# A change to a kernel

A Trainium2 kernel in Tile. Each change is traced through the code before it is run; then its result is given, and at the end why.

## The inputs

From the reference program:

~~~python
kernel_name = 'mk_gnn_resnorm_d1_gnn_r8_6c7342'
_drawn_inputs = setup_inputs
def setup_inputs(seed: int=0):
    np.random.seed(seed)
    _w = jnp.asarray
    def _rec_inputs():
        import jax
        import jax.numpy as jnp
        _gk = jax.random.key(seed)
        x = -0.0005121 + 1.001 * jax.random.normal(jax.random.fold_in(_gk, 1), (12500, 64), jnp.float32)
        _s = jax.random.randint(jax.random.fold_in(_gk, 2), (100000,), 0, 12500, jnp.int32)
        _d = jax.random.randint(jax.random.fold_in(_gk, 3), (100000,), 0, 12500, jnp.int32)
        _loop = jnp.arange(12500, dtype=jnp.int32)
        src = jnp.concatenate([_s, _d, _loop])
        dst = jnp.concatenate([_d, _s, _loop])
        _o = jnp.argsort(dst, stable=True)
        src = src[_o]
        dst = dst[_o]
        edge_attr_32 = 0.000216709 + 1.00012 * jax.random.normal(jax.random.fold_in(_gk, 12), (212500, 32), jnp.float32)
        return (x, src, dst, edge_attr_32)
    x, src, dst, edge_attr_32 = _rec_inputs()
    def _L0_gnn_setup():
        import jax, jax.numpy as jnp
        import numpy as np
        N_NODES = 6250
        N_EDGES = 100000
        D_NODE = 64
        D_EDGE = 32
        D_HID = 128
        def _mlp(x, W1, b1, W2, b2):
            return jax.nn.relu(x @ W1 + b1) @ W2 + b2
        key = jax.random.key(seed)
        ks = jax.random.split(key, 12)
        inp = {'nodes': jax.random.normal(ks[0], (N_NODES, D_NODE), dtype=jnp.float32), 'row': jax.random.randint(ks[1], (N_EDGES,), 0, N_NODES, dtype=jnp.int32), 'col': jax.random.randint(ks[2], (N_EDGES,), 0, N_NODES, dtype=jnp.int32), 'edge_features': jax.random.normal(ks[3], (N_EDGES, D_EDGE), dtype=jnp.float32)}
        d_in_msg = 2 * D_NODE + D_EDGE
        inp['mW1'] = jax.random.normal(ks[4], (d_in_msg, D_HID), dtype=jnp.float32) / np.sqrt(d_in_msg)
        inp['mb1'] = jnp.zeros((D_HID,), dtype=jnp.float32)
        inp['mW2'] = jax.random.normal(ks[5], (D_HID, D_NODE), dtype=jnp.float32) / np.sqrt(D_HID)
        inp['mb2'] = jnp.zeros((D_NODE,), dtype=jnp.float32)
        d_in_upd = 2 * D_NODE
        inp['uW1'] = jax.random.normal(ks[6], (d_in_upd, D_HID), dtype=jnp.float32) / np.sqrt(d_in_upd)
        inp['ub1'] = jnp.zeros((D_HID,), dtype=jnp.float32)
        inp['uW2'] = jax.random.normal(ks[7], (D_HID, D_NODE), dtype=jnp.float32) / np.sqrt(D_HID)
        inp['ub2'] = jnp.zeros((D_NODE,), dtype=jnp.float32)
        return inp
    _L0_gnn_all = _L0_gnn_setup()
    _L0_gnn_in = {k: v for k, v in _L0_gnn_all.items() if k in ('mW1', 'mb1', 'mW2', 'mb2', 'uW1', 'ub1', 'uW2', 'ub2')}
    del _L0_gnn_all
    return {'x': x, 'src': src, 'dst': dst, 'edge_attr_32': edge_attr_32, 'L0_gnn_mW1': _L0_gnn_in['mW1'], 'L0_gnn_mb1': _L0_gnn_in['mb1'], 'L0_gnn_mW2': _L0_gnn_in['mW2'], 'L0_gnn_mb2': _L0_gnn_in['mb2'], 'L0_gnn_uW1': _L0_gnn_in['uW1'], 'L0_gnn_ub1': _L0_gnn_in['ub1'], 'L0_gnn_uW2': _L0_gnn_in['uW2'], 'L0_gnn_ub2': _L0_gnn_in['ub2']}
def setup_inputs(seed=0):
    import zlib
    import numpy as np
    out = dict(_drawn_inputs(seed))
    spreads = {'L0_gnn_mb1': (0.0, 0.1),
     'L0_gnn_mb2': (0.0, 0.1),
     'L0_gnn_ub1': (0.0, 0.437),
     'L0_gnn_ub2': (0.0, 0.358)}
    factors = {}
    for name, (base, spread) in spreads.items():
        noise = np.random.default_rng([zlib.crc32(name.encode()), seed]).standard_normal(out[name].shape)
        drawn = base * np.exp(spread * noise) if base else spread * noise
        out[name] = jnp.asarray(drawn.astype(out[name].dtype))
    for name, factor in factors.items():
        out[name] = (out[name] * factor).astype(out[name].dtype)
    return out
~~~

## The kernel

This version passes the check below. Parts that the changes do not touch are left out, as marked.

~~~python
from contextlib import ExitStack
import numpy as np
import concourse.bass as bass
import concourse.tile as tile
from concourse import mybir
from concourse.masks import make_identity
from concourse._compat import with_exitstack
F32 = mybir.dt.float32
BF16 = mybir.dt.bfloat16
I32 = mybir.dt.int32
AF = mybir.ActivationFunctionType
ALU = mybir.AluOpType
ET = mybir.EngineType
PSUM = bass.MemoryType.PSUM
DRAM = bass.MemoryType.DRAM
P = 128
N = 12500
E = 212500
D = 64
DE = 32
H = 128
EPS = 1e-5
W = 32
# ... lines 24 to 55 stand in the diff
@with_exitstack
def ordered(ctx: ExitStack, tc: tile.TileContext, a, ok):
    nc = tc.nc
    x, out = a["x"], a["out"]
    const = ctx.enter_context(tc.tile_pool(name="const", bufs=1))
# ... lines 61 to 157 stand in the diff
    nc.scalar.dma_start(b2, a["mb2"][:, None])
    u1s = const.tile([D, H], F32, name="u1s")
    nc.scalar.dma_start(u1s, a["uW1"][D:, :])
    ux = const.tile([D + 1, H], F32, name="ux")
    nc.scalar.dma_start(ux[1 : D + 1, :], a["uW1"][:D, :])
    ub1 = const.tile([H, 1], F32, name="ub1")
# ... lines 164 to 172 stand in the diff
    wc = const.tile([H, H], F32, name="wc")
# ... lines 174 to 225 stand in the diff
        return t, c, sum(tiles_of(g))
    def window(g):
        if g >= G:
            return
        if g % SB == 0:
            n = min(SB, G - g)
            _, v = nc.values_load_multi_w_load_instructions(
                start_i[0:1, g : g + n], engines=[ET.SP, ET.DVE], min_val=0, max_val=N - 1,
                skip_runtime_bounds_check_because="they were clamped to the nodes on the chip",
            )
# ... lines 236 to 253 stand in the diff
        pre = prp.tile([P, TG, H], F32, name="pre")
# ... lines 255 to 282 stand in the diff
        nc.vector.tensor_tensor(agg[:, at], sg[:, :W], agg[:, at], ALU.add)
        nc.vector.tensor_tensor(xc[0:1, at], sg[0:1, W:], xc[0:1, at], ALU.add)
    def update(base, p, n):
        rows, q = slice(base, base + p * n), p * n
        def load():
            xin = up.tile([P, 4, D], F32, name="xin")
            nc.sync.dma_start(xin[:p, :n], x[rows, :].rearrange("(p n) d -> p n d", p=p))
            return xin
        def first(xin):
            u_ps = ups.tile([H, CH], F32, name="u_ps")
            nc.tensor.matmul(u_ps[:, :q], wc, agg[:, rows], start=True, stop=False)
# ... lines 294 to 307 stand in the diff
            mv = up.tile([P, 4, nc.vector.BN_AGGR_DIM], F32, name="mv")
            for k in range(n):
                nc.vector.bn_stats(stats[:p, k], y[:p, k])
                nc.vector.bn_aggr(mv[:p, k], stats[:p, k])
            rstd = up.tile([P, 4], F32, name="rstd")
            nc.scalar.activation(rstd[:p, :n], mv[:p, :n, 1], AF.Sqrt, bias=eps[:p])
            return y, mv, rstd
        def third(ymr):
            y, mv, rstd = ymr
            nc.vector.reciprocal(rstd[:p, :n], rstd[:p, :n])
            o = up.tile([P, 4, D], F32, name="o")
            for k in range(n):
                nc.vector.tensor_scalar(
                    o[:p, k], y[:p, k], mv[:p, k, 0:1], rstd[:p, k : k + 1],
                    ALU.subtract, ALU.mult,
# ... lines 323 to 329 stand in the diff
        if not now and waiting and waiting[0][0] <= g:
            steps = waiting.pop(0)[1]
            now = [steps[0](), *steps[1:]]
        elif now:
            got = now[1](now[0])
# ... lines 335 to 352 stand in the diff
            step_update(g - 2)
            add(g - 2, sg)
    while now or waiting:
        step_update(G)
R = 4
FULL = E // (P * R)
TAIL = E - FULL * R * P
LOAD = 8
NEAR = 3
ROWS = (N + P + P - 1) // P * P
SUMS = H + 1
CHUNKS = [(c * P * R, P, R) for c in range(N // (P * R))]
REST = N - len(CHUNKS) * P * R
CHUNKS.append((N - REST, REST // 2, 2))
assert REST % 2 == 0 and REST // 2 <= P and 0 < TAIL < P
@with_exitstack
def unordered(ctx: ExitStack, tc: tile.TileContext, a):
    nc = tc.nc
    x, out, src, dst = a["x"], a["out"], a["src"], a["dst_cols"]
    mW1, mb1, uW1 = a["mW1"], a["mb1"], a["uW1"]
    const = ctx.enter_context(tc.tile_pool(name="zconst", bufs=1))
    dram = ctx.enter_context(tc.tile_pool(name="zdram", bufs=1, space=DRAM))
    NF = FULL * R
    src_sb = const.tile([P, NF + 1], I32, name="zsrc_sb")
    nc.sync.dma_start(src_sb, src)
    dst_sb = const.tile([P, NF + 1], I32, name="zdst_sb")
    nc.scalar.dma_start(dst_sb, dst[:, : NF + 1])
    w1ab = const.tile([D + 1, 2, H], F32, name="w1ab")
    nc.sync.dma_start(w1ab[:D], mW1[0 : 2 * D, :].rearrange("(s k) h -> k s h", s=2))
    nc.vector.memset(w1ab[D : D + 1, 0, :], 0.0)
    nc.sync.dma_start(w1ab[D : D + 1, 1, :], mb1[None, :])
    w1c = const.tile([DE, H], F32, name="w1c")
    nc.sync.dma_start(w1c, mW1[2 * D :, :])
    w2 = const.tile([H, D], F32, name="w2")
    nc.sync.dma_start(w2, a["mW2"])
    b2 = const.tile([1, D], F32, name="zb2")
    nc.sync.dma_start(b2, a["mb2"][None, :])
    u1 = const.tile([D, 2, H], F32, name="u1")
    nc.sync.dma_start(u1, uW1.rearrange("(s k) h -> k s h", s=2))
    u1b = const.tile([H, 1], F32, name="u1b")
    nc.sync.dma_start(u1b, a["ub1"][:, None])
    u2 = const.tile([H, D], F32, name="zu2")
    nc.sync.dma_start(u2, a["uW2"])
    u2b = const.tile([1, D], F32, name="zu2b")
    nc.sync.dma_start(u2b, a["ub2"][None, :])
    xT_sb = const.tile([D + 1, N], F32, name="xT_sb")
    nc.vector.memset(xT_sb[D : D + 1, :], 1.0)
    nc.scalar.dma_start(xT_sb[:D, :], a["xT"])
    ident = const.tile([P, P], F32, name="zident")
    make_identity(nc, ident)
    ones = const.tile([P, P], F32, name="zones")
    nc.vector.memset(ones, 1.0)
    eps = const.tile([P, 1], F32, name="zeps")
    nc.vector.memset(eps, EPS)
    before = const.tile([P, P], F32, name="before")
    nc.gpsimd.affine_select(
        before, ones, pattern=[[-1, P]], base=0, channel_multiplier=1,
        compare_op=ALU.is_gt, fill=0.0,
    )
    spare = const.tile([P, 1], F32, name="spare")
    nc.gpsimd.iota(spare, pattern=[[0, 1]], base=N, channel_multiplier=1,
                   allow_small_or_imprecise_dtypes=True)
    dst_f = const.tile([P, NF + 1], F32, name="zdst_f")
    away = const.tile([P, NF + 1], F32, name="away")
    nc.vector.tensor_copy(dst_f, dst_sb)
    nc.vector.tensor_scalar(away, dst_f, -1.0, spare, ALU.mult, ALU.add)
    tables = [dram.tile([ROWS, SUMS], F32, name=f"sums{r}") for r in range(R)]
    per = ROWS // P
    part = per // 3
    assert part * 3 == per
    with tc.tile_pool(name="zero", bufs=1) as zp:
        zero = zp.tile([P, part * SUMS], F32, name="zzero")
        nc.vector.memset(zero, 0.0)
        for t in tables:
            flat = t.rearrange("(p a) w -> p (a w)", p=P)
            for k in range(3):
                nc.sync.dma_start(flat[:, k * part * SUMS : (k + 1) * part * SUMS], zero)
    by_src = dram.tile([N, H], F32, name="by_src")
    by_dst = dram.tile([N, H], F32, name="zby_dst")
    with tc.tile_pool(name="nodes", bufs=3) as np_, tc.tile_pool(
        name="znodes_ps", bufs=2, space=PSUM
    ) as nps:
        for base, p, n in CHUNKS:
            s = np_.tile([P, R, H], F32, name="za")
            d = np_.tile([P, R, H], F32, name="zb")
            ps = nps.tile([P, R, 2, H], F32, name="zps")
            for k in range(n):
                nc.tensor.matmul(
                    ps[:p, k].rearrange("p s h -> p (s h)"), xT_sb[:, base + k : base + p * n : n],
                    w1ab.rearrange("k s h -> k (s h)"), start=True, stop=True,
                )
            nc.vector.tensor_copy(s[:p, :n], ps[:p, :n, 0, :])
            nc.scalar.activation(d[:p, :n], ps[:p, :n, 1, :], AF.Copy)
            rows = slice(base, base + p * n)
            nc.sync.dma_start(by_src[rows, :].rearrange("(p n) h -> p n h", p=p), s[:p, :n])
            nc.scalar.dma_start(by_dst[rows, :].rearrange("(p n) h -> p n h", p=p), d[:p, :n])
    with tc.tile_pool(name="zef", bufs=3) as efp, tc.tile_pool(
        name="zgather", bufs=NEAR + 2
    ) as gp, tc.tile_pool(name="zedge", bufs=3) as ep, tc.tile_pool(
        name="zedge_ps", bufs=2, space=PSUM
    ) as eps_:
        ef_tiles = {}
        gathered = {}
        span = LOAD * R * P
        def load(b):
            c0, c1 = b * span, min(E, (b + 1) * span)
            if c0 < c1:
                t = efp.tile([DE, span], F32, name="ef_t")
                nc.sync.dma_start(t[:, : c1 - c0], a["efT"][:, c0:c1])
# ... lines 462 to 464 left out
        def gather(g):
            m, p = tiles(g)
            s = gp.tile([P, R, H], F32, name="zs")
            d = gp.tile([P, R, H], F32, name="zd")
            for j in range(m):
                t = g * R + j
                for o, table, idx in ((s, by_src, src_sb), (d, by_dst, dst_sb)):
                    nc.gpsimd.indirect_dma_start(
                        out=o[:p, j, :], out_offset=None, in_=table[:, :],
                        in_offset=bass.IndirectOffsetOnAxis(ap=idx[:p, t : t + 1], axis=0),
                    )
            gathered[g] = s, d
        def edges(g):
            m, p = tiles(g)
            t0 = g * R
            row = eps_.tile([P, R, P], F32, name="row")
            same = ep.tile([P, R, P], F32, name="same")
            sums = ep.tile([P, R, SUMS], F32, name="sums")
            earlier = ep.tile([P, R], F32, name="earlier")
            unused = ep.tile([P, P], F32, name="unused")
            rows_to = ep.tile([P, R], I32, name="rows_to")
            go = ep.tile([P, R], F32, name="go")
            for j in range(m):
                nc.tensor.transpose(
                    row[:p, j, :p], dst_f[:p, t0 + j : t0 + j + 1].to_broadcast([p, p]),
                    ident[:p, :p],
                )
            for j in range(m):
                col = dst_f[:p, t0 + j : t0 + j + 1]
                nc.vector.scalar_tensor_tensor(
                    same[:p, j, :p], row[:p, j, :p], col, ones[:p, :p],
                    op0=ALU.is_equal, op1=ALU.mult, accum_out=sums[:p, j, H:SUMS],
                )
                nc.vector.scalar_tensor_tensor(
                    unused[:p, :p], row[:p, j, :p], col, before[:p, :p],
                    op0=ALU.is_equal, op1=ALU.mult, accum_out=earlier[:p, j : j + 1],
                )
            nc.vector.scalar_tensor_tensor(
                go[:p, :m], earlier[:p, :m], 0.0, away[:p, t0 : t0 + m],
                op0=ALU.is_gt, op1=ALU.mult,
            )
            nc.vector.tensor_tensor(rows_to[:p, :m], go[:p, :m], dst_f[:p, t0 : t0 + m], ALU.add)
# ... lines 507 to 511 left out
            s, d = gathered.pop(g)
            pre = ep.tile([P, R, H], F32, name="zpre")
            nc.vector.tensor_tensor(pre[:p, :m], hp[:p, :m], s[:p, :m], ALU.add)
            nc.vector.tensor_tensor(pre[:p, :m], pre[:p, :m], d[:p, :m], ALU.add)
            h = ep.tile([P, R, H], F32, name="zh")
            nc.scalar.activation(h[:p, :m], pre[:p, :m], AF.Relu)
# ... lines 518 to 520 left out
            nc.scalar.activation(sums[:p, :m, :H], sp[:p, :m], AF.Copy)
            for j in range(m):
                nc.gpsimd.indirect_dma_start(
                    out=tables[j][:, :],
                    out_offset=bass.IndirectOffsetOnAxis(ap=rows_to[:p, j : j + 1], axis=0),
                    in_=sums[:p, j, :], in_offset=None, compute_op=ALU.add,
# ... lines 527 to 529 left out
        for g in range(NEAR):
            gather(g)
        for g in range(FULL + 1):
            if g % LOAD == 0:
                load(g // LOAD + 2)
            if g + NEAR <= FULL:
                gather(g + NEAR)
            edges(g)
    with tc.tile_pool(name="zupd", bufs=2) as up, tc.tile_pool(
        name="zupd_in", bufs=2
    ) as ip, tc.tile_pool(name="zupd_ps", bufs=2, space=PSUM) as ups, tc.tile_pool(
        name="zupd_ps1", bufs=1, space=PSUM
    ) as ups1:
        for base, p, n in CHUNKS:
            rows = slice(base, base + p * n)
            q = p * n
            tab = ip.tile([P, R, R, SUMS], F32, name="tab")
            for r in range(R):
                eng = nc.sync if r % 2 else nc.scalar
                eng.dma_start(
                    tab[:p, r, :n], tables[r][rows, :].rearrange("(p n) w -> p n w", p=p)
                )
            xin = ip.tile([P, R, D], F32, name="zxin")
            nc.sync.dma_start(xin[:p, :n], x[rows, :].rearrange("(p n) d -> p n d", p=p))
            nc.vector.tensor_tensor(tab[:p, 0, :n], tab[:p, 0, :n], tab[:p, 1, :n], ALU.add)
            nc.vector.tensor_tensor(tab[:p, 2, :n], tab[:p, 2, :n], tab[:p, 3, :n], ALU.add)
            nc.vector.tensor_tensor(tab[:p, 0, :n], tab[:p, 0, :n], tab[:p, 2, :n], ALU.add)
            hT_ps = ups.tile([H, P * R], F32, name="hT_ps")
            cT_ps = ups1.tile([1, P * R], F32, name="cT_ps")
            for k in range(n):
                nc.tensor.transpose(hT_ps[:, k * p : (k + 1) * p], tab[:p, 0, k, :H], ident[:p, :p])
                nc.tensor.transpose(cT_ps[:, k * p : (k + 1) * p], tab[:p, 0, k, H:SUMS],
                                    ident[:p, :p])
            hT = up.tile([H, P * R], F32, name="hT")
            nc.scalar.activation(hT[:, :q], hT_ps[:, :q], AF.Copy)
            cT = up.tile([1, P * R], F32, name="cT")
            nc.vector.tensor_copy(cT[:, :q], cT_ps[:, :q])
            ag_ps = ups1.tile([D, P * R], F32, name="ag_ps")
            nc.tensor.matmul(ag_ps[:, :q], w2, hT[:, :q], start=True, stop=False)
            nc.tensor.matmul(ag_ps[:, :q], b2, cT[:, :q], start=False, stop=True)
            ag = up.tile([D, P * R], F32, name="ag")
            nc.vector.tensor_copy(ag[:, :q], ag_ps[:, :q])
            xk = up.tile([D, P * R], F32, name="xk")
            for k in range(n):
                nc.vector.tensor_copy(xk[:, k * p : (k + 1) * p],
                                      xT_sb[:D, base + k : base + q : n])
            u_ps = ups.tile([H, P * R], F32, name="zu_ps")
            nc.tensor.matmul(u_ps[:, :q], u1[:, 0, :], xk[:, :q], start=True, stop=False)
            nc.tensor.matmul(u_ps[:, :q], u1[:, 1, :], ag[:, :q], start=False, stop=True)
            u = up.tile([H, P * R], F32, name="zu")
            nc.scalar.activation(u[:, :q], u_ps[:, :q], AF.Relu, bias=u1b)
            o_ps = ups.tile([P, R, D], F32, name="o_ps")
            for k in range(n):
                nc.tensor.matmul(o_ps[:p, k], u[:, k * p : (k + 1) * p], u2,
                                 start=True, stop=False)
                nc.tensor.matmul(o_ps[:p, k], ones[:1, :p], u2b, start=False, stop=True)
            y = up.tile([P, R, D], F32, name="zy")
            nc.vector.tensor_tensor(y[:p, :n], o_ps[:p, :n], xin[:p, :n], ALU.add)
            stats = up.tile([P, R, nc.vector.BN_STATS_DIM], F32, name="zstats")
            mv = up.tile([P, R, nc.vector.BN_AGGR_DIM], F32, name="zmv")
            for k in range(n):
                nc.vector.bn_stats(stats[:p, k], y[:p, k])
                nc.vector.bn_aggr(mv[:p, k], stats[:p, k])
            rstd = up.tile([P, R], F32, name="zrstd")
            nc.scalar.activation(rstd[:p, :n], mv[:p, :n, 1], AF.Sqrt, bias=eps[:p])
            nc.vector.reciprocal(rstd[:p, :n], rstd[:p, :n])
            o = up.tile([P, R, D], F32, name="zo")
            for k in range(n):
                nc.vector.tensor_scalar(
                    o[:p, k], y[:p, k], mv[:p, k, 0:1], rstd[:p, k : k + 1],
                    ALU.subtract, ALU.mult,
                )
            nc.sync.dma_start(out[rows, :].rearrange("(p n) d -> p n d", p=p), o[:p, :n])
@with_exitstack
def gnn_layer(ctx: ExitStack, tc: tile.TileContext, a):
    nc = tc.nc
    flag = ctx.enter_context(tc.tile_pool(name="flag", bufs=1))
    ok = flag.tile([1, 1], I32, name="ok")
    with tc.manual_schedule():
        ordered(tc, a, ok)
    good = nc.values_load(ok[0:1, 0:1], min_val=0, max_val=1,
                          skip_runtime_bounds_check_because="a comparison's result")
    with tc.If(good == 0):
        with tc.manual_schedule():
            unordered(tc, a)
def kernel(**inputs):
    import concourse.bacc as bacc
    from concourse.bass_utils import run_bass_kernel_spmd
    v = {k.removeprefix("L0_gnn_"): np.asarray(a) for k, a in inputs.items()}
    x, ef = v["x"], v["edge_attr_32"]
    def padded(d, n, fill):
        return np.concatenate([d, np.full(n - len(d), fill, d.dtype)])
    arrays = {
# ... lines 623 to 629 stand in the diff
        "mW2T": v["mW2"].T,
    }
    for k in ("mW1", "mb1", "mW2", "mb2", "uW1", "ub1", "uW2", "ub2"):
        arrays[k] = v[k]
    nc = bacc.Bacc("TRN2", target_bir_lowering=False, num_devices=1)
    given, args = {}, {}
    for k, a in arrays.items():
        given[f"in_{k}"] = a = np.ascontiguousarray(a)
        args[k] = nc.dram_tensor(f"in_{k}", a.shape, mybir.dt.from_np(a.dtype),
                                 kind="ExternalInput").ap()
    args["out"] = nc.dram_tensor("out", (N, D), F32, kind="ExternalOutput").ap()
    with tile.TileContext(nc) as tc:
        gnn_layer(tc, args)
    r = run_bass_kernel_spmd(nc, [given], core_ids=[0])
    return r.results[0]["out"]
~~~

## The check

Each version is built for the chip and then run in the instruction-level simulator with its race detector on. The run must end, and the outputs must be finite and agree with the reference within bounds. A version can fail by a data race, a semaphore race, a deadlock, NaN or inf, wrong values, a read of memory that it has not written, or a refusal by the build. The simulator fills memory that was never written with NaN and refuses most reads of bytes that still belong to an earlier tile. Tile gives a tile its slot at its first write; tiles of one tag take their slots in the order in which the code first writes them, while other ready work may be reordered; a deadlock over slots is found when the kernel is built. The race detector takes semaphore waits and drains, with what follows from them, as order. Queue order serves between TensorE's matmuls and transposes, except in the row-tile case below; on another engine it does not order a compute instruction's write after an earlier compute instruction's read, whatever the distance. It also counts as data races, when nothing orders them, two engines on one PSUM bank and 32-partition quadrant, reads included; two matmuls from different row tiles of one tiling mode into one bank and quadrant; and two Pool instructions in which different Q7 cores both read or both write the same 16 partitions, the cores being counted from each operand's start partition. A wait on an engine's compute instruction covers its earlier compute instructions. Most reads of SBUF or PSUM bytes last written under another tensor's name are refused, padding included.

## Change 1, to the kernel above

~~~diff
--- before.py
+++ after.py
@@ -24,32 +24,26 @@
 TG = 3
 GE = TG * P
 G = (E + GE - 1) // GE
-GB = (G + P - 1) // P
 SB = 4
-AHEAD = 12
+AHEAD = 16
+NEXT = 4
 NT = (E + P - 1) // P
 NP = N + 44
 CH = 512
 def tiles_of(g):
     n = min(GE, E - g * GE)
     return [min(P, n - j * P) for j in range((n + P - 1) // P)]
-def runs(sizes):
-    if len(set(sizes)) == 1:
-        return [(0, len(sizes), sizes[0])]
-    return [(j, 1, p) for j, p in enumerate(sizes)]
 def plan():
     import math
-    ends = [c * CH for c in range(1, N // CH + 1)] + [N]
-    chunks, b, g = [], 0, 0
-    for e in ends:
-        while g < G:
-            q = min(1.0, g * GE / E)
-            margin = 6.0 * math.sqrt((E - N) * q * (1 - q)) * N / E + 6
-            if g * GE * N / E - margin >= e:
-                break
-            g += 1
+    def node(g, sign):
+        q = min(1.0, g * GE / E)
+        return g * GE * N / E + sign * (6.0 * math.sqrt((E - N) * q * (1 - q)) * N / E + 6)
+    chunks, b = [], 0
+    for e in [c * CH for c in range(1, N // CH + 1)] + [N]:
+        opens = next((g for g in range(G) if node(g, 1) + W >= b), G)
+        closes = next((g for g in range(G) if node(g, -1) >= e), G)
         n = e - b
-        chunks.append((b, P, n // P, g) if n % P == 0 else (b, n // 2, 2, g))
+        chunks.append((b, *((P, n // P) if n % P == 0 else (n // 2, 2)), opens, closes))
         b = e
     return chunks
 PLAN = plan()
@@ -61,97 +55,100 @@
     dram = ctx.enter_context(tc.tile_pool(name="dram", bufs=1, space=DRAM))
     gp = ctx.enter_context(tc.tile_pool(name="gather", bufs=AHEAD + 2))
     stp = ctx.enter_context(tc.tile_pool(name="st", bufs=3))
-    bp = ctx.enter_context(tc.tile_pool(name="bout", bufs=3))
+    bp = ctx.enter_context(tc.tile_pool(name="bout", bufs=2))
+    iop = ctx.enter_context(tc.tile_pool(name="iota_ps", bufs=1, space=PSUM))
+    ups = ctx.enter_context(tc.tile_pool(name="upd_ps", bufs=1, space=PSUM))
     early = ctx.enter_context(ExitStack())
     temp = early.enter_context(tc.tile_pool(name="temp", bufs=1))
-    ones = const.tile([P, P], F32, name="ones")
-    nc.vector.memset(ones, 1.0)
-    xc = const.tile([D + 1, NP], F32, name="xc")
-    nc.sync.dma_start(xc[0:1, :].rearrange("o (p n) -> o p n", p=P), ones[:, : NP // P])
-    w1 = const.tile([D + 1, 2, H], F32, name="w1")
-    nc.vector.memset(w1[0:1, 0, :], 0.0)
-    nc.scalar.dma_start(w1[1 : D + 1], a["mW1"][0 : 2 * D, :].rearrange("(s k) h -> k s h", s=2))
-    nc.scalar.dma_start(w1[0:1, 1, :], a["mb1"][None, :])
-    step = 2048
-    for i, c0 in enumerate(range(0, N, step)):
-        c1 = min(N, c0 + step)
-        (nc.scalar, nc.sync)[i % 2].dma_start(xc[1 : D + 1, c0:c1], a["xT"][:, c0:c1])
     src_sb = const.tile([P, NT], I32, name="src_sb")
-    nc.sync.dma_start(src_sb, a["src"])
-    NW = 8
-    wm = [const.tile([2 * DE, H], F32, name=f"wm{i}") for i in range(NW)]
-    for t in wm:
-        nc.scalar.dma_start(t[DE:, :], a["mW1"][2 * D :, :])
+    first = AHEAD * TG
+    nc.sync.dma_start(src_sb[:, :first], a["src"][:, :first])
+    gathered = {}
+    def gather(g):
+        s = gp.tile([P, TG, W + D], F32, name="s")
+        for j, p in enumerate(tiles_of(g)):
+            t = g * TG + j
+            nc.gpsimd.indirect_dma_start(
+                out=s[:p, j, W:], out_offset=None, in_=x[:, :],
+                in_offset=bass.IndirectOffsetOnAxis(ap=src_sb[:p, t : t + 1], axis=0),
+            )
+        gathered[g] = s
     iota_i = const.tile([P, W], F32, name="iota_i")
     nc.gpsimd.iota(iota_i, pattern=[[1, W]], base=0, channel_multiplier=0,
                    allow_small_or_imprecise_dtypes=True)
-    place = const.tile([W, 1], F32, name="place")
-    nc.gpsimd.iota(place, pattern=[[0, 1]], base=0, channel_multiplier=1,
-                   allow_small_or_imprecise_dtypes=True)
     ident = const.tile([P, P], F32, name="ident")
     make_identity(nc, ident)
-    ident_b = const.tile([P, P], BF16, name="ident_b")
-    nc.vector.tensor_copy(ident_b, ident)
+    for g in range(AHEAD):
+        gather(g)
+    ones = const.tile([P, P], F32, name="ones")
+    nc.vector.memset(ones, 1.0)
     eps = const.tile([P, 1], F32, name="eps")
     nc.vector.memset(eps, EPS)
-    by_src = dram.tile([N, H], F32, name="by_src")
-    by_dst = dram.tile([N + W, H], F32, name="by_dst")
     zero = const.tile([W, H], F32, name="zero")
     nc.vector.memset(zero, 0.0)
-    nps = early.enter_context(tc.tile_pool(name="nodes_ps", bufs=4, space=PSUM))
-    def table(s, to):
-        for i, (base, p, n, _) in enumerate(PLAN):
-            ps = nps.tile([P, 4, H], F32, name="ps")
-            for k in range(n):
-                nc.tensor.matmul(ps[:p, k], xc[:, base + k : base + p * n : n], w1[:, s, :],
-                                 start=True, stop=True)
-            t = bp.tile([P, 4, H], F32, name="t")
-            if i % 2:
-                nc.vector.tensor_copy(t[:p, :n], ps[:p, :n])
-            else:
-                nc.scalar.activation(t[:p, :n], ps[:p, :n], AF.Copy)
-            (nc.scalar, nc.sync)[i % 2].dma_start(
-                to[base : base + p * n, :].rearrange("(p n) h -> p n h", p=p), t[:p, :n])
-    table(0, by_src)
-    gathered = {}
-    def gather(g):
-        s = gp.tile([P, TG, H], F32, name="s")
-        for j, p in enumerate(tiles_of(g)):
-            t = g * TG + j
-            nc.gpsimd.indirect_dma_start(
-                out=s[:p, j, :], out_offset=None, in_=by_src[:, :],
-                in_offset=bass.IndirectOffsetOnAxis(ap=src_sb[:p, t : t + 1], axis=0),
-            )
-        gathered[g] = s
-    for g in range(AHEAD):
-        gather(g)
-    nc.sync.dma_start(by_dst[N:, :], zero)
-    table(1, by_dst)
-    dst_i = temp.tile([P, GB, GE], I32, name="dst_i")
-    nc.sync.dma_start(dst_i, a["dst_rows"].rearrange("(b p) e -> p b e", p=P))
-    dst_f = temp.tile([P, GB, GE], F32, name="dst_f")
-    nc.vector.tensor_copy(dst_f, dst_i)
-    dl = const.tile([P, GB, GE], BF16, name="dl")
-    for b in range(GB):
-        nc.vector.tensor_scalar(dl[:, b, :], dst_f[:, b, :], dst_f[:, b, 0:1], None, ALU.subtract)
-    dlc = const.tile([P, G * TG], F32, name="dlc")
+    iota = iop.tile([P, W], F32, name="iota")
+    nc.vector.tensor_copy(iota, iota_i)
+    xc = const.tile([D + 1, NP], F32, name="xc")
+    first_i = temp.tile([P, G], I32, name="first_i")
+    nc.sync.dma_start(first_i, a["firsts"].to_broadcast([P, G]))
     dlc_i = temp.tile([P, G * TG], I32, name="dlc_i")
     nc.sync.dma_start(dlc_i, a["dst_cols"])
-    first_i = temp.tile([P, G], I32, name="first_i")
-    nc.sync.dma_start(first_i, a["firsts"].to_broadcast([P, G]))
+    nc.sync.dma_start(xc[0:1, :].rearrange("o (p n) -> o p n", p=P), ones[:, : NP // P])
+    w1b = const.tile([D + 1, H], F32, name="w1b")
+    nc.scalar.dma_start(w1b[0:1, :], a["mb1"][None, :])
+    nc.scalar.dma_start(w1b[1 : D + 1, :], a["mW1"][D : 2 * D, :])
+    cuts = [0, 3 * CH, 12 * CH, N]
+    for c0, c1 in zip(cuts, cuts[1:]):
+        nc.scalar.dma_start(xc[1 : D + 1, c0:c1], a["xT"][:, c0:c1])
+    NW = 6
+    wm = [const.tile([P, H], F32, name=f"wm{i}") for i in range(NW)]
+    for t in wm:
+        nc.sync.dma_start(t[W : W + D, :], a["mW1"][:D, :])
+        nc.sync.dma_start(t[D + W :, :], a["mW1"][2 * D :, :])
+    nc.sync.dma_start(src_sb[:, first:], a["src"][:, first:])
     first_f = temp.tile([P, G], F32, name="first_f")
     nc.vector.tensor_copy(first_f, first_i)
+    lo, hi = np.zeros(G), np.full(G, float(N - 1))
+    for base, p, n, opens, closes in PLAN:
+        lo[closes:] = base + p * n
+        hi[:opens] = np.minimum(hi[:opens], base - W)
+    def steps(v):
+        at = [0, *(np.flatnonzero(np.diff(v)) + 1).tolist(), len(v)]
+        return [(i, j, float(v[i])) for i, j in zip(at, at[1:])]
+    bound = temp.tile([1, G], F32, name="bound")
+    def set_bound(v):
+        for i, j, value in steps(v):
+            nc.vector.memset(bound[:, i:j], value)
+    set_bound(hi)
+    start_f = temp.tile([1, G], F32, name="start_f")
+    nc.vector.tensor_scalar(start_f, first_f[0:1, :], 0.0, None, ALU.max)
+    nc.vector.tensor_tensor(start_f, start_f, bound, ALU.min)
+    start_i = const.tile([1, G], I32, name="start_i")
+    nc.vector.tensor_copy(start_i, start_f)
+    dlc = const.tile([P, G * TG], F32, name="dlc")
     nc.vector.tensor_copy(dlc, dlc_i)
     nc.vector.tensor_tensor(
         dlc.rearrange("p (g j) -> p g j", j=TG), dlc.rearrange("p (g j) -> p g j", j=TG),
         first_f.unsqueeze(2).to_broadcast([P, G, TG]), ALU.subtract,
     )
-    start_f = temp.tile([1, G], F32, name="start_f")
-    nc.vector.tensor_scalar(start_f, first_f[0:1, :], 0.0, float(N - 1), ALU.max, ALU.min)
-    start_i = const.tile([1, G], I32, name="start_i")
-    nc.vector.tensor_copy(start_i, start_f)
-    agg = const.tile([P, NP], F32, name="agg")
-    nc.vector.memset(agg, 0.0)
+    by_dst = dram.tile([N + W, H], F32, name="by_dst")
+    nc.sync.dma_start(by_dst[N:, :], zero)
+    tables = list(PLAN)
+    def table():
+        base, p, n, _, _ = tables.pop(0)
+        ps = ups.tile([H, CH], F32, name="u_ps").rearrange("p (n h) -> p n h", n=4)
+        for k in range(n):
+            nc.tensor.matmul(ps[:p, k], xc[:, base + k : base + p * n : n], w1b,
+                             start=True, stop=True)
+        t = bp.tile([P, 4, H], F32, name="t")
+        nc.scalar.activation(t[:p, :n], ps[:p, :n], AF.Copy)
+        nc.scalar.dma_start(
+            by_dst[base : base + p * n, :].rearrange("(p n) h -> p n h", p=p), t[:p, :n])
+    def tables_for(g):
+        while tables and tables[0][3] <= g:
+            table()
+    SOON = NEXT + 4
+    tables_for(SOON)
     w2t = const.tile([D, H], F32, name="w2t")
     nc.scalar.dma_start(w2t, a["mW2T"])
     b2 = const.tile([D, 1], F32, name="b2")
@@ -164,9 +161,9 @@
     nc.scalar.dma_start(ub1, a["ub1"][:, None])
     u2 = const.tile([H, D], F32, name="u2")
     nc.scalar.dma_start(u2, a["uW2"])
-    u2b = const.tile([1, D], F32, name="u2b")
-    nc.scalar.dma_start(u2b, a["ub2"][None, :])
-    wps = nps.tile([P, 4, H], F32, name="ps")
+    u2b = const.tile([P, D], F32, name="u2b")
+    nc.scalar.dma_start(u2b, a["ub2"][None, :].to_broadcast([P, D]))
+    wps = ups.tile([H, CH], F32, name="u_ps").rearrange("p (n h) -> p n h", n=4)
     nc.tensor.matmul(wps[:, 0], w2t, u1s, start=True, stop=True)
     nc.tensor.matmul(wps[0:1, 1], b2, u1s, start=True, stop=True)
     nc.tensor.matmul(wps[:, 2, 0:1], u1s, b2, start=True, stop=True)
@@ -174,52 +171,37 @@
     nc.vector.tensor_copy(wc, wps[:, 0])
     nc.vector.tensor_copy(ux[0:1, :], wps[0:1, 1])
     nc.vector.tensor_tensor(ub1, ub1, wps[:, 2, 0:1], ALU.subtract)
-    valid = temp.tile([P, GB], F32, name="valid")
-    nc.vector.memset(valid, 0.0)
-    off = temp.tile([P, GE], F32, name="off")
-    for b in range(GB):
-        p = min(P, G - b * P)
-        nc.vector.tensor_scalar(off[:p], dst_f[:p, b, :], dst_f[:p, b, 0:1], (1 - W) / 2,
-                                ALU.subtract, ALU.add)
-        nc.vector.tensor_tensor(off[:p], off[:p], off[:p], ALU.mult)
-        nc.vector.tensor_scalar(off[:p], off[:p], ((W - 1) / 2) ** 2, 0.0, ALU.is_le, ALU.add,
-                                accum_out=valid[:p, b : b + 1])
-    bound = temp.tile([1, G], F32, name="bound")
-    lim, g0 = 0, 0
-    for base, p, n, g in PLAN:
-        if g > g0:
-            nc.vector.memset(bound[:, g0:g], float(lim))
-        g0, lim = g, base + p * n
-    if g0 < G:
-        nc.vector.memset(bound[:, g0:], float(lim))
-    late = temp.tile([1, G], F32, name="late")
-    nlate = temp.tile([1, 1], F32, name="nlate")
-    nc.vector.tensor_tensor(late, start_f, bound, ALU.is_lt)
-    nc.vector.tensor_reduce(nlate, late, mybir.AxisListType.X, ALU.add)
-    vps = nps.tile([P, 4, H], F32, name="ps")
-    nc.tensor.matmul(vps[0:1, 0, :GB], ones[:, 0:1], valid, start=True, stop=True)
+    off = temp.tile([P, G * TG], F32, name="off")
+    valid = temp.tile([P, 1], F32, name="valid")
+    nc.vector.scalar_tensor_tensor(off, dlc, 1.0 - W, dlc, op0=ALU.add, op1=ALU.mult)
+    nc.vector.tensor_scalar(off, off, 0.0, 0.0, ALU.is_le, ALU.add, accum_out=valid)
+    wrong = temp.tile([1, 2, G], F32, name="wrong")
+    nc.vector.tensor_tensor(wrong[:, 0], first_f[0:1, :], bound, ALU.is_gt)
+    set_bound(lo)
+    nc.vector.tensor_tensor(wrong[:, 1], first_f[0:1, :], bound, ALU.is_lt)
+    nwrong = temp.tile([1, 1], F32, name="nwrong")
+    nc.vector.tensor_reduce(nwrong, wrong, mybir.AxisListType.XY, ALU.add)
+    vps = ups.tile([H, CH], F32, name="u_ps")
+    nc.tensor.matmul(vps[0:1, 0:1], ones[:, 0:1], valid, start=True, stop=True)
     nv = temp.tile([1, 1], F32, name="nv")
-    nc.vector.tensor_reduce(nv, vps[0:1, 0, :GB], mybir.AxisListType.X, ALU.add)
-    nc.vector.tensor_tensor(nv, nv, nlate, ALU.subtract)
+    nc.vector.tensor_tensor(nv, vps[0:1, 0:1], nwrong, ALU.subtract)
     nc.vector.tensor_scalar(ok, nv, float(E), None, ALU.is_equal)
+    agg = const.tile([P, NP], F32, name="agg")
+    nc.vector.memset(agg, 0.0)
     early.close()
     ep = ctx.enter_context(tc.tile_pool(name="edge", bufs=3))
     up = ctx.enter_context(tc.tile_pool(name="upd", bufs=2))
-    iop = ctx.enter_context(tc.tile_pool(name="iota_ps", bufs=1, space=PSUM))
-    bcp = ctx.enter_context(tc.tile_pool(name="bc_ps", bufs=2, space=PSUM))
+    xtp = ctx.enter_context(tc.tile_pool(name="xt_ps", bufs=2, space=PSUM))
     prp = ctx.enter_context(tc.tile_pool(name="pre_ps", bufs=2, space=PSUM))
     sgp = ctx.enter_context(tc.tile_pool(name="sg_ps", bufs=2, space=PSUM))
-    ups = ctx.enter_context(tc.tile_pool(name="upd_ps", bufs=1, space=PSUM))
-    iota = iop.tile([P, W], F32, name="iota")
-    nc.vector.tensor_copy(iota, iota_i)
-    counts = const.tile([W, G], F32, name="counts")
-    st, starts, hs, ohs = {}, {}, {}, {}
+    counts = const.tile([D + W, G], F32, name="counts")
+    st, starts, hs = {}, {}, {}
     def inputs(b):
         if b * SB >= G:
             return
         c0, c1 = b * SB * GE, min(E, (b + 1) * SB * GE)
-        t = stp.tile([2 * DE, SB * GE], F32, name="st")
-        nc.sync.dma_start(t[DE:, : c1 - c0], a["efT"][:, c0:c1])
+        t = stp.tile([P, SB * GE], F32, name="st")
+        nc.sync.dma_start(t[D + W :, : c1 - c0], a["efT"][:, c0:c1])
         st[b] = t
     def columns(g):
         t, c = st[g // SB], (g % SB) * GE
@@ -236,18 +218,23 @@
             for i in range(n):
                 starts[g + i] = v[i]
         nc.sync.dma_start(wm[g % NW][:W, :], by_dst[bass.ds(starts[g], W), :])
-    def places(g):
+    def onehot(g):
         if g >= G:
             return
+        nc.vector.tensor_tensor(
+            gathered[g][:, :, :W], iota.unsqueeze(1).to_broadcast([P, TG, W]),
+            dlc[:, g * TG : (g + 1) * TG].unsqueeze(2).to_broadcast([P, TG, W]), ALU.is_equal,
+        )
+    def turn(g):
+        if g >= G:
+            return
+        s = gathered[g]
         t, c, n = columns(g)
-        b, k = divmod(g, P)
-        bc = bcp.tile([W, GE], F32, name="bc")
-        nc.tensor.matmul(bc[:, :n], ident_b[:, k : k + 1].to_broadcast([P, W]), dl[:, b, :n],
-                         start=True, stop=True)
-        nc.vector.tensor_scalar(
-            t[:W, c : c + n], bc[:, :n], place, 0.0, ALU.is_equal, ALU.add,
-            accum_out=counts[:, g : g + 1],
-        )
+        xt = xtp.tile([D + W, GE], F32, name="xt")
+        for j, p in enumerate(tiles_of(g)):
+            nc.tensor.transpose(xt[:, j * P : j * P + p], s[:p, j, :], ident[:p, :p])
+        nc.scalar.activation(t[: D + W, c : c + n], xt[:, :n], AF.Copy,
+                             accum_out=counts[:, g : g + 1])
     def hidden(g):
         t, c, n = columns(g)
         sizes = tiles_of(g)
@@ -255,28 +242,21 @@
         for j, p in enumerate(sizes):
             nc.tensor.matmul(pre[:p, j, :], t[:, c + j * P : c + j * P + p], wm[g % NW],
                              start=True, stop=True)
-        s = gathered.pop(g)
-        z = ep.tile([P, TG, H], F32, name="z")
         h = ep.tile([P, TG, H], F32, name="h")
-        for j, m, p in runs(sizes):
-            nc.vector.tensor_tensor(z[:p, j : j + m], pre[:p, j : j + m], s[:p, j : j + m],
-                                    ALU.add)
-            nc.scalar.activation(h[:p, j : j + m], z[:p, j : j + m], AF.Relu)
-        oh = ep.tile([P, TG, W], F32, name="oh")
-        nc.vector.tensor_tensor(
-            oh, iota.unsqueeze(1).to_broadcast([P, TG, W]),
-            dlc[:, g * TG : (g + 1) * TG].unsqueeze(2).to_broadcast([P, TG, W]), ALU.is_equal,
-        )
-        hs[g], ohs[g] = h, oh
+        if len(set(sizes)) == 1:
+            nc.scalar.activation(h, pre, AF.Relu)
+        else:
+            for j, p in enumerate(sizes):
+                nc.scalar.activation(h[:p, j, :], pre[:p, j, :], AF.Relu)
+        hs[g] = h
     def sums(g):
-        h, oh = hs.pop(g), ohs.pop(g)
+        h, s = hs.pop(g), gathered.pop(g)
         sizes = tiles_of(g)
         sg = sgp.tile([P, 2 * W], F32, name="sg")
+        nc.tensor.transpose(sg[0:1, W:], counts[:W, g : g + 1], ident[:W, :W])
         for j, p in enumerate(sizes):
-            nc.tensor.matmul(sg[:, :W], h[:p, j, :], oh[:p, j, :],
+            nc.tensor.matmul(sg[:, :W], h[:p, j, :], s[:p, j, :W],
                              start=j == 0, stop=j == len(sizes) - 1)
-        nc.tensor.matmul(sg[0:1, W:], counts[:, g : g + 1], ident[:W, :W],
-                         start=True, stop=True)
         return sg
     def add(g, sg):
         at = bass.ds(starts.pop(g), W)
@@ -294,14 +274,15 @@
             nc.tensor.matmul(u_ps[:, :q], ux, xc[:, rows], start=False, stop=True)
             u = up.tile([H, CH], F32, name="u")
             nc.scalar.activation(u[:, :q], u_ps[:, :q], AF.Relu, bias=ub1)
+            nc.vector.tensor_tensor(xin[:p, :n], xin[:p, :n],
+                                    u2b[:p].unsqueeze(1).to_broadcast([p, n, D]), ALU.add)
             return xin, u
         def second(xu):
             xin, u = xu
             o_ps = ups.tile([H, CH], F32, name="u_ps")[:, : 4 * D].rearrange(
                 "p (n d) -> p n d", n=4)
             for k in range(n):
-                nc.tensor.matmul(o_ps[:p, k], u[:, k:q:n], u2, start=True, stop=False)
-                nc.tensor.matmul(o_ps[:p, k], ones[:1, :p], u2b, start=False, stop=True)
+                nc.tensor.matmul(o_ps[:p, k], u[:, k:q:n], u2, start=True, stop=True)
             y = up.tile([P, 4, D], F32, name="y")
             nc.vector.tensor_tensor(y[:p, :n], o_ps[:p, :n], xin[:p, :n], ALU.add)
             stats = up.tile([P, 4, nc.vector.BN_STATS_DIM], F32, name="stats")
@@ -323,7 +304,7 @@
                 )
             nc.sync.dma_start(out[rows, :].rearrange("(p n) d -> p n d", p=p), o[:p, :n])
         return [load, first, second, third]
-    waiting = [(g, update(base, p, n)) for base, p, n, g in PLAN]
+    waiting = [(closes, update(base, p, n)) for base, p, n, _, closes in PLAN]
     now = []
     def step_update(g):
         nonlocal now
@@ -335,18 +316,21 @@
             now = [got, *now[2:]] if len(now) > 2 else []
     inputs(0)
     inputs(1)
-    for g in range(6):
+    for g in range(NEXT):
         window(g)
-    places(0)
-    places(1)
+    onehot(0)
+    onehot(1)
+    turn(0)
     for g in range(G + 2):
         if g < G:
             if g % SB == 0:
                 inputs(g // SB + 2)
             if g + AHEAD < G:
                 gather(g + AHEAD)
-            window(g + 6)
-            places(g + 2)
+            tables_for(g + SOON)
+            window(g + NEXT)
+            onehot(g + 2)
+            turn(g + 1)
             hidden(g)
         if g > 1:
             sg = sums(g - 2)
@@ -623,7 +607,6 @@
         "x": x,
         "xT": x.T,
         "src": padded(v["src"], NT * P, 0).reshape(NT, P).T,
-        "dst_rows": padded(v["dst"], GB * P * GE, -1).reshape(GB * P, GE),
         "dst_cols": padded(v["dst"], G * TG * P, -1).reshape(G * TG, P).T,
         "firsts": v["dst"][::GE].reshape(1, G),
         "efT": ef.T,
~~~

### Trace

1. Hunks in order.
- Constants: `AHEAD` 16, `NEXT` 4; `plan` adds `opens` and `closes` per chunk.
- Setup: `by_src` goes; `gather` reads `x` into `s[:p, j, W:]`, tile [128, 3, 96]; `iop` and `ups` open early; `by_dst` is built lazily by `table()` on tag `u_ps`; `wm` becomes [128, 128], `NW` 6; `start_f` is clamped by `hi`.
- `u2b` is broadcast to [128, 64]; `wps` moves to `u_ps`.
- `ok` comes from `dlc` and `wrong`; `agg` is zeroed later; `xtp` replaces `bcp`; `counts` is [96, G]; `st` is [128, 1536].
- `onehot` and `turn` replace `places`.
- `hidden` drops `z` and `oh`; `sums` takes counts by a transpose before the matmuls.
- `first` adds `u2b` to `xin`; `second` drops the bias matmul.
- Main loop adds `tables_for`, `onehot`, `turn`; the input `dst_rows` goes.

2. Counts. GE = 384, G = 554, since 553·384 = 212352 leaves 148 edges, sizes [128, 20]. NT = 1661 and G·TG = 1662. The last gather column is 553·3+1 = 1660, inside `src_sb`. The first 16 gathers read columns 0..47, and `first` = 48 loads exactly those.

3. PSUM banks. `iota` 1, `u_ps` 1 (2048 bytes), `xt` [96, 384] fp32 1536 bytes ×2, `pre` 1536 bytes ×2, `sg` ×2: 8 of 8. Each `xt` transpose lies inside its bank.

4. SBUF per partition. `xc` and `agg` 50176 each, `src_sb` 6644, `dlc` 6648, `start_i` and `counts` 2216 each, `wm` 3072, small constants about 5 KiB: near 126 KB. `gather` 18×1152 = 20736, `st` 18432, `bout` 4096: about 169 KB. `temp` adds 2·6648 + 4·2216 + 4432, about 27 KB, reaching 196 KB. After `early.close()`, `edge` 4608 and `upd` about 11 KB replace it. The Trainium skill, "SBUF — State Buffer", gives about 208 KiB usable, more than 5 KiB above either total.

5. Partition layout. `s` columns are one-hot 0..31 and `x[src]` 32..95. The transpose puts them on rows 0..95 of `xt`, the copy into `t[: D + W]`, and `efT` lands in `t[D + W :]`, rows 96..127. `wm` matches: window on `[:W]`, `mW1[:D]` on 32..95, `mW1[2 * D :]` on 96..127. `by_dst` is `mb1 + x·mW1[D:2D]`, the same half as `w1[:, 1]` before. Every engine operand starts at partition 0 in `ordered`.

6. Are unwritten bytes read in group 553? `onehot` writes `[:, :, :W]` on all 128 partitions. `turn` reads `s[:128, 0, :]` and `s[:20, 1, :]`, both gathered, writes `xt` columns 0..147, and copies `xt[:, :n]` with n = 148. `hidden` takes the per-tile branch, and `sums` reads `h[:20, 1]`, `s[:20, 1, :W]`. All are written.

7. Gather slots, 18. At trip g the code gathers g+16, then `sums(g - 2)` pops the last reader: tiles g−2..g+16 would number 19. Trip 0 gathers tile 16, trip 1 tile 17, which makes tiles 0..17, all 18 slots. Trip 2 gathers tile 18 before `sums(0)`, the last reader of tile 0, is issued. Does that close a cycle? The first write of tile 18 is an `indirect_dma_start` on the Pool queue. `sums(0)` runs on TensorE behind `tables_for(10)`, `turn(3)` and `hidden(2)`, which need tiles 2 and 3 gathered, `onehot(3)` on VectorE from trip 1, and SP and ScalarE DMAs. None of them waits on gather 18 or on later Pool work, as the loop puts only gathers on that queue. `onehot(18)` comes at trip 16, long after the release. So gather 18 stalls until `sums(0)` ends and proceeds; each later trip repeats this with one tile of lag. The first reader of tile g+16 is 14 trips away, so no cycle forms. How `manual_schedule` treats a slot released later in program order is a guess here.

8. `u_ps`, one slot, shared by `table()`, `wps`, `vps`, `first` and `second`. Each use is written and evacuated inside its own function: `table` by the ScalarE copy, `first` by the Relu, `second` by the add into `y`. No tile stays live across the next allocation. `st`: `inputs(b+2)` is issued at trip 4b, when tile b−1 was last read by `hidden(4b−1)`; three slots suffice. `wm`: `window(g + 4)` overwrites the slot read by `hidden(g − 2)`, already issued.

9. Does a window read `by_dst` rows not yet written? Chunk at base b is tabled once `opens ≤ g + 8`. `window(g + 4)` reads rows start..start+31. For any chunk with `opens > g+4`, `hi` clamps start to at most base−32, so the read ends at base−1. Chunks with `opens ≤ g+4` were issued at least four trips earlier, or by `tables_for(SOON)`. Chunk 0 has `opens` 0, so `hi[:0]` is empty. Chunk 1: node(g,1)+32 ≥ 512 is met near g = 21 (474 + 31 + 6 + 32). Rows N..N+31 come from `zero`. The read is dynamic, `bass.ds(starts[g], W)`, and Tile orders it after the writes already issued to the `by_dst` pool tile. The later table writes follow earlier window reads, which adds backward waits only. This read is the most exposed one, and the clamp closes it.

10. Does `table()` read `xc` row 0 while it still holds ones? `add` raises `xc[0:1, at]` by counts at start..start+31 of group g−2. A chunk tabled at trip g has `opens > g+7`, so all earlier adds end below its base by the same clamp. The bias enters once.

11. `sums`. The fp32 transpose writes `sg[0:1, W:]` first; the `start=True` matmul follows. The Trainium skill, "PSUM — Partial Sum Buffer", states that a first matmul clears written-bits over the bank and leaves data alone. The counts survive, nothing accumulates onto them, and no clearing instruction falls inside the three-matmul group. `counts[:W, g]` is the row sum of the transposed one-hot over n real edges, written by `turn(g)` three trips earlier.

12. `ok`. `off = (dlc − 31)·dlc ≤ 0` holds exactly for 0..31. Padding −1 minus a first node near 12490 gives a positive product, so it is not counted. A group spans about 23 nodes. `wrong[:, 0]` reads `bound` as `hi` before `set_bound(lo)` rewrites it; Tile tracks that write-after-read. Were `ok` 0, the unchanged `unordered` rewrites `out`.

13. Update. `ub2` enters once through `xin`, and `o_ps[:p, k]` is now a single start-and-stop matmul. The `wps` matmuls are unchanged. Lines 462 onward that are left out lie in the untouched fallback.

14. Weighing. No printed line gives a certain fault. The possible ones, in rank: a slot deadlock at build from step 7, where no cycle was found; a dynamic read of `by_dst` rows not yet written, closed by `hi[:opens] = np.minimum(hi[:opens], base - W)` with `tables_for(g + SOON)`; a build refusal with all 8 banks in use. The forecast is a pass.

Verdict before the run: it passes the check (chance of passing: 66 in 100).

### Result

The version passed the check. It also gave the right result on a Trainium2 chip.

## Why change 1 passed

A near version failed with a data race:

~~~text
PsumBankConflict: PSUM bank conflict (core 0): PE WRITE(sg_19536) and the earlier PE WRITE(sg_19536) both use PSUM bank 7, partitions 0-31, and nothing orders them: the earlier instruction is PE instruction #5782 and engine PE is only synchronized with PE instructions through #5776. PSUM collision: two Tensor Engine matmuls from different row tiles (stationary operands at SBUF partitions 0 and 64, tiling mode 32x128) write the same PSUM bank quadrant (partitions 0-127 and 0-0) without ordering. The PE array runs different row tiles of one tiling mode concurrently; on trn2 this is NRT error 1004 (PSUM_COLLISION) at 4 or more fp32 columns per matmul and silently wrong sums at 1-2 columns.
[cut]
~~~

From that version to this one (the hunks that bear on the fault; 3 others are left out):

~~~diff
--- before.py
+++ after.py
@@ -66,9 +66,9 @@
     gathered = {}
     def gather(g):
-        s = gp.tile([P, TG, D + W], F32, name="s")
+        s = gp.tile([P, TG, W + D], F32, name="s")
         for j, p in enumerate(tiles_of(g)):
             t = g * TG + j
             nc.gpsimd.indirect_dma_start(
-                out=s[:p, j, :D], out_offset=None, in_=x[:, :],
+                out=s[:p, j, W:], out_offset=None, in_=x[:, :],
                 in_offset=bass.IndirectOffsetOnAxis(ap=src_sb[:p, t : t + 1], axis=0),
             )
@@ -250,8 +254,8 @@
         sizes = tiles_of(g)
         sg = sgp.tile([P, 2 * W], F32, name="sg")
+        nc.tensor.transpose(sg[0:1, W:], counts[:W, g : g + 1], ident[:W, :W])
         for j, p in enumerate(sizes):
-            nc.tensor.matmul(sg[:, :W], h[:p, j, :], s[:p, j, D:],
+            nc.tensor.matmul(sg[:, :W], h[:p, j, :], s[:p, j, :W],
                              start=j == 0, stop=j == len(sizes) - 1)
-        nc.tensor.transpose(sg[0:1, W:], counts[D:, g : g + 1], ident[D : D + W, D : D + W])
         return sg
     def add(g, sg):
~~~

The most exposed place is `sums`, where two kinds of TensorE writes share one bank, `sg`. The near version issued `nc.tensor.transpose(sg[0:1, W:], counts[D:, g : g + 1], ...)` after the `sg[:, :W]` matmuls. Its operand starts at partition 64, while `h[:p, j, :]` starts at 0. The message names this pair: `sg`, stationary operands at partitions 0 and 64, tiling mode 32x128, output partitions 0-127 and 0-0.

The rule comes from the message and from the Trainium skill, "PSUM — Partial Sum Buffer": different row tiles of one tiling mode may not write one bank and quadrant at once, whatever the columns, and queue order does not separate them.

The counts operand has 32 rows. The matmuls have 128 rows in every group but the last, whose second tile has 148 − 128 = 20 rows. That matmul is likely the earlier write, as it alone fits a 32-row mode and stood directly before the transpose.

The passing version moves the one-hot to `s[..., :W]`, so the counts land on partitions 0..31, and reads `counts[:W, g : g + 1]` with `ident[:W, :W]`. Every TensorE writer of `sg` now starts at partition 0, one row tile, where queue order serves. The transpose also moved ahead of the matmuls; that move alone is not run.

The trace in hindsight. The forecast was right, but the trace never asked about row tiles in `sg`. Step 5 states the closing fact, "Every engine operand starts at partition 0", without tying it to that hazard; step 11 checks only written-bits; step 14 ranks a slot deadlock first and the `by_dst` read second, and does not list `sg`. Step 11 is right that `turn(g)`, at trip g−1, comes three trips before `sums(g)`, at trip g+2; for group 0, `turn(0)` precedes the loop. Step 9 is off by one: node(g,1)+32 ≥ 512 is first met at g = 20 (452 + 29 + 6 + 32 = 519), not 21. Step 7 says the first reader is "14 trips away", which is false: `onehot`, 14 trips away, writes the tile, and its first reader is `turn`, 15 trips away. Step 7 rested on a guess about `manual_schedule`; the result settles that 18 slots build without deadlock, and that 8 banks and the SBUF total fit.

To carry over. When a change adds a matmul or transpose of 32 rows or fewer into a PSUM tile that other matmuls write, compare the start partitions of the operands, including the short tail tile of the last group. Different starts in one tiling mode collide in a bank and quadrant even on disjoint columns when nothing orders them.
